# A change to a kernel

A Trainium2 kernel in raw Bass. Each change is traced through the code before it is run; then its result is given, and at the end why.

## The inputs

From the reference program:

~~~python
kernel_name = 'mk_seq_preln_d2_jaxref_r8_88e21c'
~~~

The reference program's inputs, by name, type and shape:

~~~text
L0_attn_x: float32 [16, 256, 128]
L0_attn_W1: float32 [128, 128]
L0_attn_b1: float32 [128]
L0_attn_W2: float32 [128, 16]
L0_attn_b2: float32 [16]
L0_attn_W3: float32 [128, 16]
L0_attn_b3: float32 [16]
L0_attn_A: float32 [128, 16]
L0_ffn_Wr: float32 [128, 9]
L0_ffn_Wg: float32 [9, 128, 352]
L0_ffn_Wu: float32 [9, 128, 352]
L0_ffn_Wd: float32 [9, 352, 128]
L1_attn_Wk: float32 [128, 128]
L1_attn_Wq: float32 [128, 128]
L1_attn_Wv: float32 [128, 128]
L1_attn_Wu: float32 [128, 128]
L1_attn_kln_w: float32 [8]
L1_attn_kln_b: float32 [8]
L1_attn_qln_w: float32 [8]
L1_attn_qln_b: float32 [8]
L1_ffn_centroids: float32 [64, 128]
L1_ffn_expert_biases: float32 [64]
L1_ffn_Ws_up: float32 [128, 64]
L1_ffn_Ws_down: float32 [64, 128]
L1_ffn_W_up: float32 [64, 128, 64]
L1_ffn_W_down: float32 [64, 64, 128]
~~~

## The kernel

This version passes the check below. Parts that the changes do not touch are left out, as marked.

~~~python
from contextlib import ExitStack
import concourse.bass as bass
from concourse import mybir
F32 = mybir.dt.float32
F32R = mybir.dt.float32r
BF16 = mybir.dt.bfloat16
I32 = mybir.dt.int32
ALU = mybir.AluOpType
ACT = mybir.ActivationFunctionType
AX = mybir.AxisListType
ds = bass.ds
P = 128
LN_EPS = 1e-5
BIG = 1.0e30
def apart(eng, passed):
    eng.sem_inc(passed, 1)
class Tickets:
    def __init__(self, eng, sem, base=0):
        self.eng, self.sem, self.base, self.n = eng, sem, base, 0
    def done(self, ins):
        ins.then_inc(self.sem, 1)
        self.n += 1
        return self.n
    def need(self, ticket):
        self.eng.wait_ge(self.sem, self.base + ticket)
    def link(self, ins):
        self.need(self.done(ins))
def bass_two_layers(nc, x, W1, b1, W2, b2, W3, b3, Wr, Wg, Wu, Wd, WkT, WqT, WvT, WuT, kln_w, kln_b, qln_w, qln_b,
                    cent, ebias, Ws_up, Ws_down, W_up, W_down, out):
    B, L, D = x.shape
    T = B * L
    NT = T // P
    N = W2.shape[1]
    M1 = D + 2 * N
    E1, _, I1 = Wg.shape
    JC = -(-I1 // P)
    IP = JC * P
    K1 = 2
    SUB = 4
    NPIECE = NT // SUB
    REG = T + P
# ... lines 42 to 48 left out
    with ExitStack() as ctx:
        def sb(name, shape, dt):
            return ctx.enter_context(nc.sbuf_tensor(name, shape, dt))
        def sem(name):
            return ctx.enter_context(nc.semaphore(name))
        ps = ctx.enter_context(nc.psum_tensor("ps", [P, 8, 512], F32))
        bank = [ps[:, i, :] for i in range(8)]
        x_res = sb("x_res", [P, NT, D], F32)
        ident = sb("ident", [P, P], F32)
        eps_c = sb("eps_c", [P, 1], F32)
        RT = 2 * SUB
        NR = NT // RT
# ... lines 61 to 70 left out
        def sb1(name, shape, dt):
            return first.enter_context(nc.sbuf_tensor(name, shape, dt))
# ... lines 73 to 75 left out
        mva = sb1("mva", [P, RT, 2], F32)
        lnva = sb1("lnva", [P, RT], F32)
        rstda = sb1("rstda", [P, RT], F32)
        stb = sb1("stb", [P, RT, 6], F32)
        mvb = sb1("mvb", [P, RT, 2], F32)
# ... lines 81 to 87 stand in the diff
        trif = sb1("trif", [P, P], F32)
        zrow = sb1("zrow", [P, P], F32)
        wr_s = sb1("wr_s", [P, E1], F32)
        rev9 = sb1("rev9", [P, RT, E1], F32)
        off9 = sb1("off9", [P, E1], F32)
# ... lines 93 to 100 stand in the diff
        lg = sb1("lg", [P, RT, E1], F32)
        r9 = sb1("r9", [P, 4, RT, E1], F32)
        r1 = sb1("r1", [P, 8, RT], F32)
        sel = sb1("sel", [P, RT, E1], BF16)
        pick = sb1("pick", [P, NT, K1, E1], F32)
        posf = sb1("posf", [P, NT, K1], F32)
        posi = sb1("posi", [P, 2, RT, K1], I32)
        base = sb1("base", [P, E1], F32)
        stg = sb1("stg", [P, E1 * I1], F32)
        stu = sb1("stu", [P, E1 * I1], F32)
        std = sb1("std", [P, E1 * JC * D], F32)
        wgh = sb1("wgh", [P, E1 * I1], F32R)
        wgl = sb1("wgl", [P, E1 * I1], F32R)
        wuh = sb1("wuh", [P, E1 * I1], F32R)
        wul = sb1("wul", [P, E1 * I1], F32R)
        wd2 = sb1("wd2", [P, E1 * JC, 2, D], F32R)
# ... lines 117 to 129 left out
        sp = mix.enter_context(nc.sbuf_tensor("sp", [P, 2, 3, SUB, D], F32))
# ... lines 131 to 147 left out
        def high(name, shape, dt):
            return ctx.enter_context(nc.sbuf_tensor(name, shape, dt, side="right"))
# ... lines 150 to 158 left out
        def sb2(name, shape, dt):
            return attn.enter_context(nc.sbuf_tensor(name, shape, dt))
        H = 16
        S = D // H
# ... lines 163 to 185 left out
        wuT = sb2("wuT", [P, D], F32)
# ... lines 187 to 228 left out
        small_in = sem("small_in")
        wg_in, wu_in, wd_in = sem("wg_in"), sem("wu_in"), sem("wd_in")
        w_hi, w_lo = sem("w_hi"), sem("w_lo")
        consts = sem("consts")
        pool_own, dve_own, act_own = sem("pool_own"), sem("dve_own"), sem("act_own")
        dve_passed, pool_passed = sem("dve_passed"), sem("pool_passed")
        mv1, rs1, xn1, tr1, tc1, zz1, zc1, sp1 = (sem(n) for n in (
            "ln1_stats", "ln1_rstd", "ln1_out", "ln1_T", "ln1_T_copied", "mix_z", "mix_z_copied", "mix_softplus"))
        mv2, rs2, xn2, tr2, tc2, lg2, df2, ex2, sl2, rk2, ps2 = (sem(n) for n in (
            "ln2_stats", "ln2_rstd", "ln2_out", "ln2_T", "ln2_T_copied", "r1_logits", "r1_diff", "r1_exp",
            "r1_sel", "r1_rank", "r1_pos"))
        scat = [sem("scat0"), sem("scat1")]
# ... lines 241 to 258 left out
            "ln4_stats", "ln4_rstd", "ln4_out", "ln4_T", "ln4_T_copied", "x4_parts", "r2_logits", "r2_copied", "r2_exp",
            "r2_weights", "r2_T", "r2_done"))
        u_up, u_cw, u_sg, u_h, u_hh, u_hl, u_dn, u_oT, u_y, u_T = (sem(n) for n in (
# ... lines 262 to 268 stand in the diff
                             "qk_spread", "v_spread"))
        c_T, c_qT, c_kT, c_S1, c_mx, c_nm, c_T2, c_q2, c_S2, c_P, c_PV, c_OT, c_F1, c_F2, c_F3, c_F4, c_F5, c_F6 = (
            sem(n) for n in ("qk_T", "q_T_copied", "k_T_copied", "scores_q", "row_max", "max_spread", "q2_T", "q2_T_copied",
                             "scores_k", "probs", "pv", "pv_copied", "att_T", "att_norm", "att_T2", "att_T2_copied",
                             "att_proj", "x3"))
        R1 = I1 - (JC - 1) * P
        QU = E1 * I1 // (NPIECE // 2 - 1)
        QC = E1 * JC // (NPIECE // 2 - 1)
        stv = std[:, :].rearrange("p (e j d) -> p e j d", e=E1, j=JC)
        stc = std[:, :].rearrange("p (c d) -> p c d", d=D)
        wdf = wd2[:, :, :, :].rearrange("p c h d -> p (c h d)")
        ACT_1, ACT_2, DVE_1, DVE_2 = 5, 1, 22, 28
        SCATTERED = 16 * RT * K1
        DVE_S, DVE_D = 4, 19
        c_q2d, c_kz, c_T3 = sem("q2_T_copied_dve"), sem("k_T_spread"), sem("k_T")
        act_own2, dve_own2 = sem("act_own2"), sem("dve_own2")
        k_first = sem("first_k_rows")
        dve_ln = sem("dve_ln")
# ... lines 287 to 292 stand in the diff
        def z_of(s):
            return ps[:, 2 + 2 * s:4 + 2 * s, 0:2 * M1].rearrange("p b (a m) -> p b a m", a=2)
        def tiles_of(eng, tile):
# ... lines 296 to 322 left out
        def over_both(w, c):
            return w[:, c, :, :].rearrange("p h s -> p (h s)").unsqueeze(1).broadcast_to([P, 2, D])
        def turns(turn, eng):
            for i in range(-3, B):
                turn(i, i // 2, i % 2, 0 <= i < B, 1 <= i <= B, -1 <= i < B - 1, -2 <= i < B - 2, -3 <= i < B - 3, i < B - 4)
# ... lines 328 to 340 stand in the diff
                          Wd[:, (JC - 1) * P:I1, :].rearrange("e p d -> p e d")).then_inc(wd_in, 16)
            def load_block(b, u):
                src = sp_.value_load(blk_src[0:1, ds(b, 1)], min_val=0, max_val=(E1 - 1) * REG + T)
                sp_.dma_start(xb[:, u, :], xs[ds(src, P), :]).then_inc(xb_in[u], 16)
            for u in range(4):
                sp_.sem_inc(ys_out[u], 16)
            def store_block(b, u):
                sp_.wait_ge(yb_r, b + 1)
                sp_.dma_start(ys[ds(b * P, P), :], yb[:, u, :]).then_inc(ys_out[u], 16)
            sp_.wait_ge(tails, 1)
            for e in range(E1):
                first_row = sp_.value_load(tail[0:1, e:e + 1], min_val=0, max_val=(E1 - 1) * REG + T)
                sp_.dma_start(xs[ds(first_row, P), :], zrow[:, :]).then_inc(tails_in, 16)
            sp_.wait_ge(list_ready, 1)
            for s in range(2):
                sp_.wait_ge(scat[s], SCATTERED * (NR // 2))
# ... lines 357 to 362 stand in the diff
            for j, w in enumerate((qln_w, kln_w, qln_b, kln_b)):
                sp_.dma_start(ln8[:, j, :], w.rearrange("(a n) -> a n", a=1).broadcast_to([P, S])).then_inc(c_in, 16)
            for b in range(4):
                sp_.wait_ge(xT_r, b + 1)
# ... lines 367 to 369 left out
            with sp_.Fori(1, NBLK // 4 - 1) as it:
                for u in range(4):
                    b = it * 4 + u
                    sp_.wait_ge(xT_r, b + 1)
# ... lines 374 to 377 left out
            for u in range(4):
                sp_.wait_ge(ys_out[u], 16 * (NBLK // 4 + 1))
            sp_.dma_start(shf[:, 0:F2], Ws_up).then_inc(sh_in, 16)
            sp_.dma_start(shf[0:F2, F2:F2 + D], Ws_down).then_inc(sh_in, 16)
            sp_.dma_start(cen_s[:, :], cent).then_inc(sh_in, 16)
            sp_.dma_start(ebi[:, :], ebias.rearrange("(a n) -> a n", a=1).broadcast_to([P, E2])).then_inc(sh_in, 16)
            PC = WC // D
            for c in range(NC):
                if c >= 2:
                    sp_.wait_ge(wd_done, c - 1)
                for q in range(PC):
                    pair = (c % (NC // 2)) * PC + q
                    dst = wst[:, c % 2, q * D:(q + 1) * D]
                    if c < NC // 2:
                        sp_.dma_start(dst.rearrange("p (two f) -> p two f", two=2),
                                      W_up[2 * pair:2 * pair + 2].rearrange("two d f -> d two f")).then_inc(w_in[c % 2], 16)
                    else:
                        sp_.dma_start(dst, W_down[2 * pair:2 * pair + 2].rearrange("two f d -> (two f) d")).then_inc(w_in[c % 2], 16)
            for p in range(2):
                sp_.sem_inc(o_out[p], 16)
            for t in range(T // TT):
                sp_.wait_ge(u_y, t + 1)
                sp_.dma_start(out_tok[:, t * SUB:(t + 1) * SUB, :], y4[:, t % 2, :, :]).then_inc(o_out[t % 2], 16)
            for p in range(2):
                sp_.wait_ge(o_out[p], 16 * ((T // TT) // 2 + 1))
        @block.gpsimd
        def _(pool):
            own = Tickets(pool, pool_own)
            own.done(pool.memset(ident[:, :], 0.0))
# ... lines 407 to 413 stand in the diff
                                         (prow[:, :], [[0, E1]], 1, 0), (iblk[:, :], [[1, NBLK]], 0, 0)):
                own.done(pool.iota(dst, pattern=pattern, base=b0, channel_multiplier=cm,
                                   allow_small_or_imprecise_dtypes=True))
            own.need(own.n)
            own.done(pool.affine_select(out=ident[:, :], in_=ident[:, :], compare_op=ALU.not_equal, fill=1.0,
                                        base=0, pattern=[[-1, P]], channel_multiplier=1))
# ... lines 420 to 442 stand in the diff
            own = Tickets(pool, pool_own, own.n)
            own.done(pool.memset(identb[:, :], 0.0))
# ... lines 445 to 469 left out
            def gather(b, p):
# ... lines 471 to 476 left out
                for u in range(2):
                    for c in range(K1):
                        pool.indirect_dma_start(
                            out=yg[:, 2 * p + u, c, :], out_offset=None, in_=ys,
                            in_offset=bass.IndirectOffsetOnAxis(ap=gps[:, p, u * K1 + c:u * K1 + c + 1], axis=0),
# ... lines 482 to 484 left out
            def p1_pool(b, p):
                pool.wait_ge(c_rq, b + 1)
                if b == 0:
                    for made in (c_n, pool_w, c_wb):
                        pool.sem_inc(made, 1)
                for n, c in ((2, 0),) if b == 0 else ((1, 1), (2, 0)):
                    cols = slice(c * D, (c + 1) * D)
                    pool.tensor_tensor(heads4(nq[:, 0, :, :], c), heads4(zs[:, p, :, :], c),
                                       rq[:, :, c * H:(c + 1) * H].unsqueeze(3).broadcast_to([P, 2, H, S]),
                                       op=ALU.mult).then_inc(c_n, 1)
                    pool.wait_ge(c_n, b * 2 + n)
                    pool.tensor_tensor(nq[:, 1, :, cols], nq[:, 0, :, cols], over_both(lnw, c), op=ALU.mult).then_inc(pool_w, 1)
                    pool.wait_ge(pool_w, b * 2 + n)
                    pool.tensor_tensor(nq[:, 0, :, cols], nq[:, 1, :, cols], over_both(lnb, c), op=ALU.add).then_inc(c_wb, 1)
            def p1_low(b, p):
# ... lines 500 to 505 left out
                for n, dst, c, o in ((2, qs, 0, 2 * S),) if b == 0 else ((1, ks, 1, S), (2, qs, 0, 2 * S)):
                    pool.wait_ge(c_nh, b * 2 + n)
                    apart(pool, pool_passed)
                    pool.tensor_tensor(dst[:, p, :, :, o:o + S], heads4(nq[:, 0, :, :], c),
                                       dst[:, p, :, :, 0:S].bitcast(F32), op=ALU.subtract).then_inc(c_lo, 1)
# ... lines 511 to 516 left out
            def parts(c, p, loads):
# ... lines 518 to 522 left out
                pool.tensor_tensor(wl[:, ds(c * WC, WC)], wst[:, p, :], wh[:, ds(c * WC, WC)].bitcast(F32),
                                   op=ALU.subtract).then_inc(wd_done, 1)
            def shared_parts():
                pool.wait_ge(sh_in, 16 * 4)
                for rows_, cols in ((slice(0, P), slice(0, F2)), (slice(0, F2), slice(F2, F2 + D))):
                    pool.tensor_copy(shh[rows_, cols], shf[rows_, cols]).then_inc(sh_done, 1)
                pool.wait_ge(sh_done, 2)
                for rows_, cols in ((slice(0, P), slice(0, F2)), (slice(0, F2), slice(F2, F2 + D))):
                    pool.tensor_tensor(shl[rows_, cols], shf[rows_, cols], shh[rows_, cols].bitcast(F32),
                                       op=ALU.subtract).then_inc(sh_done, 1)
            def expert_rows():
                pool.tensor_tensor(id64[:, :], ident[:, 0:E2], ident[:, E2:2 * E2], op=ALU.add).then_inc(d_const, 1)
# ... lines 535 to 538 left out
                pool.tensor_copy(selr[:, :, :], id64[:, :].unsqueeze(2).broadcast_to([P, E2, F2])).then_inc(d_const, 1)
# ... lines 540 to 556 left out
            def pool_tile(t, p, before, N, S):
                for u in range(1, NU, 2):
                    pool.wait_ge(u_hh, t * NU + u + 1)
                    apart(pool, pool_passed)
                    pool.tensor_tensor(hl4[:, u % 3, :], h4[:, u % 3, :], hh4[:, u % 3, :].bitcast(F32),
                                       op=ALU.subtract).then_inc(u_hlp, 1)
            tiles_of(pool, pool_tile)
# ... lines 564 to 576 stand in the diff
            def rstd_of(own, bufs, ready, stats, n):
                m, l, r = bufs
                act.wait_ge(stats, n + 1)
                own.link(act.activation(l[:, :], m[:, :, 1], ACT.Ln, bias=eps_c[:, 0:1]))
                act.activation(r[:, :], l[:, :], ACT.Exp, scale=-0.5).then_inc(ready, 1)
            def copy_T(dst, first_bank, ready, made, n, s):
# ... lines 583 to 627 stand in the diff
                act.activation(xbh[:, v, :], bank[0][:, 0:D], ACT.Copy).then_inc(xh_r, 1)
            def silu(b, v):
                act.wait_ge(gu_r, b + 1)
                act.activation(sg[:, v, :], bank[4 + v][:, 0:I1], ACT.Silu).then_inc(sg_r, 1)
            def h_hi(b, v):
                act.wait_ge(hT_r, b + 1)
                act.activation(hh[:, v, :], bank[2 + v][:, 0:IP], ACT.Copy).then_inc(hh_r, 1)
# ... lines 635 to 654 left out
            act.activation(wqh[:, :], wqkv[:, :], ACT.Copy).then_inc(c_w, 1)
            act.wait_ge(c_w, 4)
            act.wait_ge(c_const, 1)
            def x4_rstd(n, p):
                act.wait_ge(d_mv, n + 1)
                act.activation(lnv[:, p, :], mv[:, p, :, 1], ACT.Ln, bias=eps_c[:, 0:1]).then_inc(act_d, 1)
                act.wait_ge(act_d, n + 1)
                act.activation(rstd[:, p, :], lnv[:, p, :], ACT.Exp, scale=-0.5).then_inc(d_rs, 1)
            def x4_T(n, p):
                act.wait_ge(d_T, n + 1)
                act.activation(xnT4[:, :, :].rearrange("p k t -> p (k t)"), x4_bank(n)[:, :], ACT.Copy).then_inc(d_Tc, 1)
            def x4_exp(n, p):
                act.wait_ge(d_afc, n + 1)
                act.activation(g4[:, 0, :, :], af[:, :, :], ACT.Exp, scale=-1.0).then_inc(d_ex, 1)
            def x4_weights(n, p):
                act.wait_ge(d_cT, n + 1)
                act.activation(cwT[:, p, :], x4_bank(n)[:, :], ACT.Copy).then_inc(d_cw, 1)
            def act_turn(i, half, p, E, F, M, P1, G, A):
                if i == -3:
                    act.preload_act_table_set(TABLE)
                b1, b2 = i + 1, i + 2
                def exp(g):
                    if E:
# ... lines 678 to 680 left out
                        act.activation(pt[:, g % 2, 0:2, :, :].rearrange("p b j k -> p (b j k)"),
                                       ps[:, 0:2, :].rearrange("p b k -> p (b k)"), ACT.Exp).then_inc(c_P, 1)
# ... lines 683 to 783 left out
            def out_copy4(t, p):
                act.wait_ge(u_dn, (t + 1) * NU)
                act.activation(oT4[:, :], bank[5 + 2 * p][:, :], ACT.Copy).then_inc(u_oT, 1)
            def act_tile(t, p, before, N, S):
                for u in range(NU):
# ... lines 789 to 793 left out
                    if u == 7 and before is None:
                        act.wait_ge(c_F3, B)
                        act.activation(ooT[:, :, :], bank[7][:, 0:2 * P].rearrange("p (u t) -> p u t", u=2),
                                       ACT.Copy).then_inc(c_F4, 1)
# ... lines 798 to 812 left out
        def _(dve):
# ... lines 814 to 824 left out
            def round_stats(own, t0, ready, bufs):
# ... lines 826 to 829 left out
                apart(dve, dve_passed)
# ... lines 831 to 833 left out
            def normed(dst, t0, m, r, scaled, n, ready):
                dve.wait_ge(scaled, n + 1)
                for j in range(RT):
                    ins = dve.tensor_scalar(dst[:, j // SUB, j % SUB:j % SUB + 1, :], x_res[:, t0 + j:t0 + j + 1, :], m[:, j, 0:1],
# ... lines 838 to 843 stand in the diff
                own1, own2 = Tickets(dve, dve_own, k * DVE_1), Tickets(dve, dve_own2, (k - 1) * DVE_2)
                r = k - 1
                t1, t2 = k * RT, (k - 1) * RT
                def chosen_row(c):
                    return lg[:, :, :] if c == 0 else r9[:, 2, :, :]
                def routed(op):
                    if two:
                        own2.need(own2.n)
                        own2.done(op())
                def logits():
                    if two:
                        dve.wait_ge(lg2, 2 * r + 2)
                        own2.done(dve.tensor_copy(
                            lg[:, :, :].rearrange("p (b k) e -> p b k e", b=2),
                            ps[:, 6:8, 0:16 * SUB].rearrange("p b (k e) -> p b k e", e=16)[:, :, :, 0:E1]))
# ... lines 859 to 872 left out
                def selected():
                    if two:
                        dve.tensor_tensor(r1[:, 3, :], r1[:, 1, :], r1[:, 0, :], op=ALU.subtract).then_inc(df2, 1)
# ... lines 876 to 878 left out
                def one_plus():
                    if two:
                        dve.wait_ge(ex2, r + 1)
# ... lines 882 to 888 left out
                def ranked():
                    if two:
                        dve.wait_ge(rk2, r + 1)
                        own2.done(dve.tensor_tensor(
                            r9[:, 3, :, :], bank[6][:, 16 * SUB:16 * SUB + RT * E1].rearrange("p (k e) -> p k e", e=E1),
                            base[:, :].unsqueeze(1).broadcast_to([P, RT, E1]), op=ALU.add))
                def counted():
                    routed(lambda: dve.tensor_tensor(base[:, :], bank[6][:, 16 * SUB + RT * E1:16 * SUB + (RT + 1) * E1], base[:, :],
                                                     op=ALU.add))
                r18 = r9[:, 0:2, :, :].rearrange("p a t e -> p (a t e)").rearrange("p (t c e) -> p t c e", c=K1, e=E1)
                def placed():
                    routed(lambda: dve.tensor_tensor(r18, r9[:, 3, :, :].unsqueeze(2).broadcast_to([P, RT, K1, E1]),
                                                     pick[:, t2:t2 + RT, :, :], op=ALU.mult))
                def positions():
                    routed(lambda: dve.tensor_reduce(posf[:, t2:t2 + RT, :], r18, axis=AX.X, op=ALU.add))
                def rows_of_lists():
                    if two:
                        if r >= 2:
                            dve.wait_ge(scat[r % 2], SCATTERED * (r // 2))
# ... lines 908 to 919 stand in the diff
                        own1.done(dve.tensor_tensor(bc[:, half, :].rearrange("p (b a) n -> p b a n", a=2),
                                                    z_of(s)[:, :, :, D:D + N],
                                                    zc[:, half, :].rearrange("p (b a) n -> p b a n", a=2), op=ALU.mult))
                        own1.need(own1.n)
                        own1.done(dve.tensor_reduce(bcs[:, half], bc[:, half, :], axis=AX.X, op=ALU.add))
                def softplus(s):
                    if one:
                        dve.wait_ge(sp1, 2 * k + s + 1)
                        inner(s)
                        for b in range(2):
                            ins = dve.scalar_tensor_tensor(sp[:, s, 1, 2 * b:2 * b + 2, :], z_of(s)[:, b, :, 0:D], 0.0,
                                                           sp[:, s, 0, 2 * b:2 * b + 2, :], ALU.max, ALU.add)
                        ins.then_inc(zc1, 1)
# ... lines 933 to 937 left out
                def added(s, j, made):
                    if one:
                        own1.need(made)
                        t = t1 + s * SUB + j
                        own1.done(dve.scalar_tensor_tensor(
                            x_res[:, t:t + 1, :], sp[:, s, 2, j:j + 1, :], bcs[:, s * SUB + j:s * SUB + j + 1],
                            x_res[:, t:t + 1, :], ALU.mult, ALU.add))
                if two:
                    dve.wait_ge(dve_own, k * DVE_1)
                    apart(dve, dve_passed)
                    round_stats(own2, t2, mv2, (stb, mvb))
                if one:
                    if k > 0:
# ... lines 951 to 962 stand in the diff
                ordered(0)
                first_of(0)
# ... lines 965 to 967 left out
                equal_top(1)
                ordered(1)
# ... lines 970 to 975 stand in the diff
                inverse()
                added(0, 0, made)
                added(0, 1, made)
# ... lines 979 to 995 stand in the diff
            own.link(dve.tensor_tensor(q9[:, 0, :], base[:, :], off9[:, :], op=ALU.subtract))
            own.done(dve.tensor_scalar(cnti[:, :], q9[:, 0, :], float(P - 1), None, ALU.add))
            own.link(dve.tensor_tensor(q9[:, 1, :], base[:, :], prow[:, :], op=ALU.add))
            dve.tensor_copy(tail[:, :], q9[:, 1, :]).then_inc(tails, 1)
            own.link(dve.tensor_single_scalar(cnti[:, :], cnti[:, :], 7, ALU.logical_shift_right))
            own.link(dve.tensor_copy(nblk[:, :], cnti[:, :]))
            own.link(dve.tensor_copy(bend[:, 0:1], nblk[:, 0:1]))
# ... lines 1003 to 1023 left out
            own.link(dve.tensor_scalar(bf[:, 2, :], bf[:, 2, :], -float((E1 - 1) * REG), float((E1 - 1) * REG),
                                       ALU.mult, ALU.add))
            own.link(dve.tensor_tensor(bf[:, 1, :], bf[:, 1, :], bf[:, 2, :], op=ALU.add))
            own.done(dve.tensor_copy(blk_e[:, :], bf[:, 0, :]))
            dve.tensor_copy(blk_src[:, :], bf[:, 1, :]).then_inc(list_ready, 1)
            pk = pick[:, :, :, :].rearrange("p t c e -> p (t c) e")
            own.link(dve.tensor_tensor(gp9[:, :, :], pk, q9[:, 2, :].unsqueeze(1).broadcast_to([P, NT * K1, E1]),
                                       op=ALU.mult))
# ... lines 1032 to 1037 stand in the diff
                                  op=ALU.subtract).then_inc(xl_r, 1)
            def h_of(b, v):
                dve.wait_ge(sg_r, b + 1)
                dve.tensor_tensor(hb[:, v, 0:I1], sg[:, v, :], bank[6 + v][:, 0:I1], op=ALU.mult).then_inc(h_r, 1)
            def h_lo(b, v, first):
# ... lines 1043 to 1045 left out
                dve.tensor_tensor(hl[:, v, :], bank[2 + v][:, 0:IP], hh[:, v, :].bitcast(F32),
                                  op=ALU.subtract).then_inc(hl_r, 1)
# ... lines 1048 to 1076 left out
            def add_rows(b, p, loads):
                for u in range(2):
                    dve.wait_ge(yg_in[2 * p + u], loads)
                for c in range(K1):
                    for u in range(2):
# ... lines 1082 to 1084 left out
                        dve.scalar_tensor_tensor(x_res[:, t, :], yg[:, 2 * p + u, c:c + 1, :], wgt[:, t, c],
                                                 x_res[:, t, :], ALU.mult, ALU.add).then_inc(x2_half if c == 0 else x2_r, 1)
# ... lines 1087 to 1098 left out
            scale = 1.0 / float(S) ** 0.5
# ... lines 1100 to 1110 left out
            def routing(n, p):
# ... lines 1112 to 1122 left out
                def low():
# ... lines 1124 to 1172 left out
            def first_keys():
                cols = slice(D, 2 * D)
# ... lines 1175 to 1185 left out
            def dve_turn(i, half, p, E, F, M, P1, G, A):
                b1, b2 = i + 1, i + 2
# ... lines 1188 to 1222 left out
                if G:
                    b3 = i + 3
# ... lines 1225 to 1283 left out
            def e_h(t, u):
# ... lines 1285 to 1288 left out
                dve.tensor_tensor(h4[:, u % 3, :], sg4[:, u % 3, :], bank[3 + u % 2][:, :], op=ALU.mult).then_inc(u_h, 1)
            def e_lo(t, u):
# ... lines 1291 to 1294 left out
                dve.tensor_tensor(hl4[r, u % 3, :], h4[r, u % 3, :], hh4[r, u % 3, :].bitcast(F32),
                                  op=ALU.subtract).then_inc(u_hl, 1)
            def result(t, p, stored=0):
# ... lines 1298 to 1300 left out
                dve.tensor_tensor(y4[:, p, :, :], bank[6][:, :].rearrange("p (k d) -> p k d", k=SUB),
                                  x_res[:, ds(t * SUB, SUB), :], op=ALU.add).then_inc(u_y, 1)
            def last_attended(u):
                if u in (1, 4):
# ... lines 1305 to 1308 left out
                    dve.tensor_tensor(oo[:, u // 4, :].rearrange("p (h s) -> p h s", h=H), o[:, :, 0:S],
                                      rc[:, u // 4, :].unsqueeze(2).broadcast_to([P, H, S]), op=ALU.mult).then_inc(c_F2, 1)
                if u == 10:
                    dve.wait_ge(c_F5, B)
                    t = slice(2 * B - 2, 2 * B)
                    dve.tensor_tensor(x_res[:, t, :], bank[7][:, 0:2 * D].rearrange("p (u d) -> p u d", u=2),
                                      x_res[:, t, :], op=ALU.add).then_inc(c_F6, 1)
# ... lines 1316 to 1330 left out
            tiles_of(dve, dve_tile)
            e_lo(T // TT - 1, NU - 1)
            result(T // TT - 1, 1, T // TT // 2 - 1)
# ... lines 1334 to 1369 stand in the diff
                    pe.matmul(o[:, 0:RT * E1], tri[:, :], sel[:, :, :].rearrange("p t e -> p (t e)"), start=True, stop=False,
                              skip_group_check=True)
                    for j in range(RT):
                        first, last = j + 1, RT + 1
                        ins = pe.matmul(o[:, first * E1:last * E1].rearrange("p (t e) -> p t e", e=E1), ones[:, :],
# ... lines 1375 to 1385 stand in the diff
                if b > 0:
                    pe.wait_ge(xl_r, b)
                pe.transpose(bank[0][:, 0:P], xb[:, u, :], ident[:, :]).then_inc(xT_r, 1)
            def expert_of(b):
                return pe.value_load(blk_e[0:1, b:b + 1], min_val=0, max_val=E1 - 1)
            def up(b, v, e):
                pe.wait_ge(xl_r, b + 1)
                for o, hi, lo in ((bank[4 + v], wgh, wgl), (bank[6 + v], wuh, wul)):
                    w = ds(e * I1, I1)
                    pe.matmul(o[:, 0:I1], xbh[:, v, :], hi[:, w], start=True, stop=False)
                    pe.matmul(o[:, 0:I1], xbh[:, v, :], lo[:, w], start=False, stop=False)
                    ins = pe.matmul(o[:, 0:I1], xbl[:, v, :], hi[:, w], start=False, stop=True)
                ins.then_inc(gu_r, 1)
            def h_T(b, v):
                pe.wait_ge(h_r, b + 1)
                for j in range(JC):
                    ins = pe.transpose(bank[2 + v][:, j * P:(j + 1) * P], hb[:, v, j * P:(j + 1) * P], ident[:, :])
# ... lines 1403 to 1408 stand in the diff
                for j in range(JC):
                    r = min(P, I1 - j * P)
                    both = wdf[0:r, ds(e * (JC * 2 * D) + j * 2 * D, 2 * D)]
                    hi = wdf[0:r, ds(e * (JC * 2 * D) + j * 2 * D, D)]
                    pe.matmul(o, hh[0:r, v, j * P:(j + 1) * P], both, start=j == 0, stop=j == JC - 1, skip_group_check=True)
                    ins = pe.matmul(o[:, 0:D], hl[0:r, v, j * P:(j + 1) * P], hi, start=False, stop=j == JC - 1,
# ... lines 1415 to 1422 stand in the diff
            for b in range(NBLK + 2):
                if b + 1 < NBLK:
# ... lines 1425 to 1453 left out
            def pe_turn(i, half, p, E, F, M, P1, G, A):
                b1, b2 = i + 1, i + 2
# ... lines 1456 to 1463 left out
                def scores_k(g):
                    if E:
# ... lines 1466 to 1471 left out
                        for c in range(2):
                            o = bank[c].rearrange("p (j k) -> p j k", j=2)
                            pe.matmul(o[:, :, 0:P], identb[:, :], msk[:, 1, 0:2, :], start=True, stop=False,
                                      skip_group_check=True)
                            for j in range(2):
                                pe.matmul(o[:, j, :], kz[:, p, g, 2 * c + j, 0:P], q2T[:, g, :], start=False, stop=True,
                                          skip_group_check=True)
# ... lines 1479 to 1485 left out
                def scores_q(g):
                    if M:
# ... lines 1488 to 1498 left out
                        for c in range(2):
                            o = bank[f + 1 + c].rearrange("p (j k) -> p j k", j=4)
                            pe.matmul(o[:, 1:4:2, :], identb[:, :], msk[:, 0, 0:2, :], start=True, stop=False,
                                      skip_group_check=True)
# ... lines 1503 to 1628 left out
            def e_up(t, p, u):
# ... lines 1630 to 1639 left out
                if u == 0:
                    o, hi, lo = bank[0][0:F2, :], shh[:, 0:F2], shl[:, 0:F2]
                else:
                    c = slice((u - 1) * P, u * P)
                    o, hi, lo = bank[u % 3][:, :], wh[:, c], wl[:, c]
# ... lines 1645 to 1653 left out
            def e_down(t, p, u):
# ... lines 1655 to 1657 left out
                if u == 0:
                    r, hi, lo = slice(0, F2), shh[0:F2, F2:F2 + D], shl[0:F2, F2:F2 + D]
                else:
                    c = slice(E2 * F2 + (u - 1) * D, E2 * F2 + u * D)
                    r, hi, lo = slice(0, P), wh[:, c], wl[:, c]
# ... lines 1663 to 1734 left out
    for i, (shape, dtype) in enumerate(_OUTS):
# ... lines 1736 to 1741 left out
~~~

## The check

Each version is built for the chip and then run in the instruction-level simulator with its race detector on. The run must end, and the outputs must be finite and agree with the reference within bounds. A version can fail by a data race, a semaphore race, a deadlock, NaN or inf, wrong values, a read of memory that it has not written, or a refusal by the build. The simulator fills memory that was never written with NaN and refuses most reads of bytes that still belong to an earlier tile.

## Change 1, to the kernel above

~~~diff
--- before.py
+++ after.py
@@ -81,7 +81,8 @@
         lnvb = sb1("lnvb", [P, RT], F32)
         rstdb = sb1("rstdb", [P, RT], F32)
         w123 = sb1("w123", [P, M1], F32)
-        bias = sb1("bias", [P, 2, M1], F32)
+        bias = sb1("bias", [P, M1], F32)
+        nba = sb1("nba", [P, M1], F32)
         tri = sb1("tri", [P, P], BF16)
         ones = sb1("ones", [P, P], BF16)
         row0 = sb1("row0", [P, P], F32)
@@ -93,8 +94,7 @@
         prow = sb1("prow", [P, E1], F32)
         iblk = sb1("iblk", [P, NBLK], F32)
         xn = sb1("xn", [P, 2, SUB, D], F32)
-        xm = sb1("xm", [P, 2, SUB, D], F32)
-        xo = sb1("xo", [P, 2, RT, D], F32)
+        xo = sb1("xo", [P, 3, RT, D], F32)
         bc = sb1("bc", [P, RT, N], F32)
         zc = sb1("zc", [P, RT, N], F32)
         bcs = sb1("bcs", [P, RT], F32)
@@ -262,7 +262,7 @@
             "e_up", "e_weight", "e_silu", "e_h", "e_hh", "e_hl", "e_down", "e_outT", "e_y", "e_out_T"))
         c_in, c_const, c_w = sem("c_in"), sem("c_const"), sem("c_w")
         act_c, dve_c1, dve_cf = sem("act_c"), sem("dve_c1"), sem("dve_cf")
-        xo_r = sem("rows_copied")
+        nb1 = sem("ln1_bias")
         c_mv, c_rs, c_xn, c_xT, c_xh, c_xl, c_z, c_zs, c_cen, c_sq, c_vs, c_rq, c_n, c_wb, c_nh, c_lo, c_dup, c_vp = (
             sem(n) for n in ("ln3_stats", "ln3_rstd", "ln3_out", "ln3_T", "ln3_T_hi", "ln3_T_lo", "qkv", "qkv_copied",
                              "qk_centred", "qk_squares", "qk_vars", "qk_rstd", "qk_scaled", "qk_affine", "qk_hi", "qk_lo",
@@ -287,6 +287,14 @@
         pool_w, act_c2, dve_nm = sem("pool_w"), sem("act_c2"), sem("dve_nm")
         u_hlp = sem("e_hl_pool")
         pool_h, u_sg0 = sem("pool_h"), sem("e_silu_shared")
+        def weight_piece(piece):
+            third = piece % 3
+            if piece < 6:
+                cols = slice(third * QU, (third + 1) * QU)
+                src, hi, lo, arrived = ((stg, wgh, wgl, wg_in), (stu, wuh, wul, wu_in))[piece // 3]
+                return src[:, cols], hi[:, cols], lo[:, cols], arrived, 1
+            cols = slice(third * QC, (third + 1) * QC)
+            return stc[:, cols, :], wd2[:, cols, 0, :], wd2[:, cols, 1, :], wd_in, JC
         def rounds(turn):
             for k in range(NR + 1):
                 turn(k, k < NR, k > 0)
@@ -328,13 +336,15 @@
         block = ctx.enter_context(nc.Block())
         @block.sync
         def _(sp_):
-            for i in range(4):
-                n = NT // 4
+            def load_x(i):
+                n = NT // NR
                 sp_.dma_start(x_res[:, i * n:(i + 1) * n, :], x_tok[:, i * n:(i + 1) * n, :]).then_inc(x_in[i], 16)
-                if i == 0:
-                    sp_.wait_ge(small_in, 16 * 10)
-            for dst, src, arrived in ((stg, Wg, wg_in), (stu, Wu, wu_in)):
-                sp_.dma_start(dst[:, :].rearrange("p (e i) -> p e i", e=E1), src.rearrange("e d i -> d e i")).then_inc(arrived, 16)
+            load_x(0)
+            sp_.dma_start(stg[:, :].rearrange("p (e i) -> p e i", e=E1), Wg.rearrange("e d i -> d e i")).then_inc(wg_in, 16)
+            load_x(1)
+            sp_.dma_start(stu[:, :].rearrange("p (e i) -> p e i", e=E1), Wu.rearrange("e d i -> d e i")).then_inc(wu_in, 16)
+            load_x(2)
+            load_x(3)
             for j in range(JC - 1):
                 sp_.dma_start(stv[:, :, j, :], Wd[:, j * P:(j + 1) * P, :].rearrange("e p d -> p e d")).then_inc(wd_in, 16)
             sp_.dma_start(stv[0:R1, :, JC - 1, :],
@@ -357,6 +367,7 @@
             sp_.wait_ge(tails_in, 16 * E1)
             for b in range(4):
                 load_block(b, b)
+            sp_.wait_ge(w_lo, 9)
             for j, w in enumerate((WqT, WkT, WvT)):
                 sp_.dma_start(wqkv[:, j * D:(j + 1) * D], w).then_inc(c_in, 16)
             sp_.dma_start(wuT[:, :], WuT).then_inc(c_in, 16)
@@ -407,7 +418,7 @@
             own.done(pool.memset(trif[:, :], 1.0))
             own.done(pool.memset(eps_c[:, :], LN_EPS))
             own.done(pool.memset(zrow[:, :], 0.0))
-            own.done(pool.memset(row0[:, :], 0.0))
+            own.done(pool.memset(row0[0:1, :], 1.0))
             own.done(pool.memset(ones[:, :], 1.0))
             for dst, pattern, cm, b0 in ((rev9[:, :, :], [[0, RT], [-1, E1]], 0, E1), (off9[:, :], [[REG, E1]], 0, 0),
                                          (base[:, :], [[REG, E1]], 0, 0),
@@ -420,23 +431,22 @@
             own.done(pool.affine_select(out=trif[:, :], in_=trif[:, :], compare_op=ALU.is_gt, fill=0.0,
                                         base=0, pattern=[[1, P]], channel_multiplier=-1))
             own.need(own.n)
-            own.done(pool.memset(row0[0:1, :], 1.0))
-            own.need(own.n)
             pool.tensor_copy(tri[:, :], trif[:, :]).then_inc(consts, 1)
             def scatter_round(r):
                 pool.wait_ge(ps2, r + 1)
-                pool.wait_ge(xo_r, 2 * r + 2)
+                pool.wait_ge(xn2, 2 * r + 2)
                 apart(pool, pool_passed)
                 for j in range(RT):
                     for c in range(K1):
                         pool.indirect_dma_start(
                             out=xs, out_offset=bass.IndirectOffsetOnAxis(ap=posi[:, r % 2, j, c:c + 1], axis=0),
-                            in_=xo[:, r % 2, j, :], in_offset=None).then_inc(scat[r % 2], 16)
+                            in_=xo[:, r % 3, j, :], in_offset=None).then_inc(scat[r % 2], 16)
             for r in range(NR):
                 scatter_round(r)
             pool.wait_ge(tails, 1)
             pool.memset(hb[:, :, :], 0.0).then_inc(consts, 1)
             pool.wait_ge(gp_r, 1)
+            pool.wait_ge(w_lo, 9)
             pool.wait_ge(tails_in, 16 * E1)
             for s in range(2):
                 pool.wait_ge(scat[s], SCATTERED * (NR // 2))
@@ -564,13 +574,10 @@
         @block.scalar
         def _(act):
             TABLE = "natural_log_exp_and_others"
+            for o, src in ((0, b1), (D, b2), (D + N, b3)):
+                act.dma_start(bias[0:1, o:o + src.shape[0]], src.rearrange("(a n) -> a n", a=1)).then_inc(small_in, 16)
             for o, src in ((0, W1), (D, W2), (D + N, W3)):
                 act.dma_start(w123[:, o:o + src.shape[1]], src).then_inc(small_in, 16)
-            for r in range(2):
-                for o, src in ((0, b1), (D, b2), (D + N, b3)):
-                    n = src.shape[0]
-                    act.dma_start(bias[:, r, o:o + n],
-                                  src.rearrange("(a n) -> a n", a=1).broadcast_to([P, n])).then_inc(small_in, 16)
             act.dma_start(wr_s[:, :], Wr).then_inc(small_in, 16)
             act.preload_act_table_set(TABLE)
             act.wait_ge(consts, 1)
@@ -583,45 +590,61 @@
                 act.wait_ge(made, 2 * n + s + 1)
                 act.activation(dst[:, s, :, :].rearrange("p k d -> p (k d)"), bank[first_bank + s][:, :],
                                ACT.Copy).then_inc(ready, 1)
-            def w_high(k, arrived, n, src, hi):
+            def w_high(piece):
+                src, hi, _, arrived, n = weight_piece(piece)
                 act.wait_ge(arrived, 16 * n)
                 act.activation(hi, src, ACT.Copy).then_inc(w_hi, 1)
             def act_round(k, one, two):
                 own1, own2 = Tickets(act, act_own, k * ACT_1), Tickets(act, act_own2, (k - 1) * ACT_2)
                 r = k - 1
-                cols, chunks = slice(r * QU, r * QU + QU), slice(r * QC, r * QC + QC)
+                def scaled(s):
+                    for j in range(s * SUB, s * SUB + SUB):
+                        ins = act.activation(xn[:, s, j % SUB, :], x_res[:, k * RT + j, :], ACT.Identity,
+                                             scale=rstda[:, j:j + 1], bias=nba[:, j:j + 1])
+                    ins.then_inc(xn1, 1)
+                def softplus(s):
+                    act.wait_ge(zz1, 2 * k + s + 1)
+                    own1.link(act.activation(sp[:, s, 0, :, :].rearrange("p (b a) d -> p b a d", a=2), z_of(s)[:, :, :, 0:D],
+                                             ACT.Abs))
+                    act.activation(zc[:, s * SUB:(s + 1) * SUB, :].rearrange("p (b a) n -> p b a n", a=2),
+                                   z_of(s)[:, :, :, D + N:M1], ACT.Copy)
+                    own1.link(act.activation(sp[:, s, 1, :, :], sp[:, s, 0, :, :], ACT.Exp, scale=-1.0))
+                    act.activation(sp[:, s, 0, :, :], sp[:, s, 1, :, :], ACT.Ln, bias=1.0).then_inc(sp1, 1)
+                def second_weight():
+                    act.wait_ge(df2, r + 1)
+                    act.activation(r1[:, 4, :], r1[:, 3, :], ACT.Exp).then_inc(ex2, 1)
                 if two:
                     rstd_of(own2, (mvb, lnvb, rstdb), rs2, mv2, r)
                 if one:
                     rstd_of(own1, (mva, lnva, rstda), rs1, mv1, k)
+                if k == 0:
+                    w_high(0)
+                    w_high(1)
+                elif one:
+                    act.wait_ge(nb1, k)
+                    scaled(0)
                 if two:
                     copy_T(xmT, 6, tc2, tr2, r, 0)
                     copy_T(xmT, 6, tc2, tr2, r, 1)
                 if one:
+                    if two:
+                        scaled(1)
                     copy_T(xnT, 0, tc1, tr1, k, 0)
                     copy_T(xnT, 0, tc1, tr1, k, 1)
+                    softplus(0)
+                if two:
+                    second_weight()
                 if one:
-                    for s in range(2):
-                        act.wait_ge(zz1, 2 * k + s + 1)
-                        own1.link(act.activation(sp[:, s, 0, :, :].rearrange("p (b a) d -> p b a d", a=2), z_of(s)[:, :, :, 0:D],
-                                                 ACT.Abs))
-                        act.activation(zc[:, s * SUB:(s + 1) * SUB, :].rearrange("p (b a) n -> p b a n", a=2),
-                                       z_of(s)[:, :, :, D + N:M1], ACT.Copy)
-                        own1.link(act.activation(sp[:, s, 1, :, :], sp[:, s, 0, :, :], ACT.Exp, scale=-1.0))
-                        act.activation(sp[:, s, 0, :, :], sp[:, s, 1, :, :], ACT.Ln, bias=1.0).then_inc(sp1, 1)
+                    softplus(1)
                     assert own1.n == ACT_1, own1.n
                 if two:
-                    act.wait_ge(df2, r + 1)
-                    act.activation(r1[:, 4, :], r1[:, 3, :], ACT.Exp).then_inc(ex2, 1)
-                    if r >= 2:
-                        act.wait_ge(scat[r % 2], SCATTERED * (r // 2))
-                    for s in range(2):
-                        act.activation(xo[:, r % 2, s * SUB:(s + 1) * SUB, :], xm[:, s, :, :], ACT.Copy).then_inc(xo_r, 1)
                     assert own2.n == ACT_2, own2.n
-                if one and two:
-                    w_high(k, wg_in, 1, stg[:, cols], wgh[:, cols])
-                    w_high(k, wu_in, 1, stu[:, cols], wuh[:, cols])
-                    w_high(k, wd_in, JC, stc[:, chunks, :], wd2[:, chunks, 0, :])
+                if k == 0:
+                    for piece in range(2, 6):
+                        w_high(piece)
+                if k == 1:
+                    for piece in range(6, 9):
+                        w_high(piece)
             rounds(act_round)
             def x_hi(b, v):
                 act.wait_ge(xT_r, b + 1)
@@ -838,6 +861,10 @@
                                             r[:, j:j + 1], ALU.subtract, ALU.mult)
                     if j % SUB == SUB - 1:
                         ins.then_inc(ready, 1)
+            def w_low(piece):
+                src, hi, lo, _, _ = weight_piece(piece)
+                dve.wait_ge(w_hi, piece + 1)
+                dve.tensor_tensor(lo, src, hi.bitcast(F32), op=ALU.subtract).then_inc(w_lo, 1)
             def wide(v):
                 return v.unsqueeze(2).broadcast_to([P, RT, E1])
             def dve_round(k, one, two):
@@ -908,12 +935,6 @@
                         own2.need(own2.n)
                         apart(dve, dve_passed)
                         dve.tensor_copy(posi[:, r % 2, :, :], posf[:, t2:t2 + RT, :]).then_inc(ps2, 1)
-                        assert own2.n == DVE_2, own2.n
-                def w_low(src, hi, low, n):
-                    if k >= 2:
-                        dve.wait_ge(w_hi, (r - 1) * 3 + n + 1)
-                        dve.tensor_tensor(low, src, hi.bitcast(F32), op=ALU.subtract).then_inc(w_lo, 1)
-                cols, chunks = slice((r - 1) * QU, r * QU), slice((r - 1) * QC, r * QC)
                 def inner(s):
                     if one:
                         half = slice(s * SUB, (s + 1) * SUB)
@@ -951,12 +972,20 @@
                         dve.wait_ge(x_in[k], 16)
                     round_stats(own1, t1, mv1, (sta, mva))
                 if two:
-                    normed(xm, t2, mvb, rstdb, rs2, r, xn2)
-                if one:
+                    if r >= 3:
+                        dve.wait_ge(scat[(r - 3) % 2], SCATTERED * ((r - 3) // 2 + 1))
+                        apart(dve, dve_passed)
+                    normed(xo[:, r % 3, :, :].rearrange("p (s j) d -> p s j d", s=2), t2, mvb, rstdb, rs2, r, xn2)
+                if k == 0:
                     normed(xn, t1, mva, rstda, rs1, k, xn1)
-                w_low(stg[:, cols], wgh[:, cols], wgl[:, cols], 0)
-                w_low(stu[:, cols], wuh[:, cols], wul[:, cols], 1)
-                w_low(stc[:, chunks, :], wd2[:, chunks, 0, :], wd2[:, chunks, 1, :], 2)
+                    w_low(0)
+                    w_low(1)
+                elif one:
+                    dve.wait_ge(rs1, k + 1)
+                    dve.scalar_tensor_tensor(nba[:, 0:RT], mva[:, :, 0], -1.0, rstda[:, :], ALU.mult, ALU.mult).then_inc(nb1, 1)
+                if k == 1:
+                    for piece in range(2, 6):
+                        w_low(piece)
                 logits()
                 top(0)
                 equal_top(0)
@@ -970,6 +999,11 @@
                 first_of(1)
                 picked(1)
                 selected()
+                ranked()
+                counted()
+                placed()
+                positions()
+                rows_of_lists()
                 softplus(0)
                 one_plus()
                 made = times_x(0)
@@ -979,17 +1013,11 @@
                 both_weights()
                 added(0, 2, made)
                 added(0, 3, made)
-                ranked()
                 softplus(1)
-                counted()
                 made = times_x(1)
-                placed()
-                added(1, 0, made)
-                added(1, 1, made)
-                positions()
-                added(1, 2, made)
-                added(1, 3, made)
-                rows_of_lists()
+                for j in range(SUB):
+                    added(1, j, made)
+                assert not two or own2.n == DVE_2, own2.n
                 assert not one or own1.n == DVE_1, own1.n
             rounds(dve_round)
             own = Tickets(dve, dve_own2, NR * DVE_2)
@@ -1032,6 +1060,10 @@
             own.link(dve.tensor_reduce(gpf[:, :], gp9[:, :, :], axis=AX.X, op=ALU.add))
             own.link(dve.tensor_tensor(gpf[:, :], posf[:, :, :].rearrange("p t c -> p (t c)"), gpf[:, :], op=ALU.subtract))
             dve.tensor_copy(gpi[:, :], gpf[:, :]).then_inc(gp_r, 1)
+            for s in range(2):
+                dve.wait_ge(scat[s], SCATTERED * (NR // 2))
+            for piece in range(6, 9):
+                w_low(piece)
             def x_lo(b, v):
                 dve.wait_ge(xh_r, b + 1)
                 dve.tensor_tensor(xbl[:, v, :], bank[0][:, 0:D], xbh[:, v, :].bitcast(F32),
@@ -1334,36 +1366,47 @@
         @block.tensor
         def _(pe):
             pe.wait_ge(consts, 1)
-            def transposed(src, first_bank, s, made, n, done):
+            def transposed(rows_of, first_bank, s, made, n, done):
                 pe.wait_ge(made, 2 * n + s + 1)
                 for j in range(SUB):
-                    ins = pe.transpose(bank[first_bank + s][:, j * P:(j + 1) * P], src[:, s, j, :], ident[:, :])
+                    ins = pe.transpose(bank[first_bank + s][:, j * P:(j + 1) * P], rows_of(j), ident[:, :])
                 ins.then_inc(done, 1)
             def biases():
                 for b in range(4):
-                    pe.matmul(bank[2 + b][:, 0:2 * M1], row0[:, :], bias[:, :, :].rearrange("p a m -> p (a m)"),
-                              start=True, stop=False, skip_group_check=True)
+                    pe.matmul(bank[2 + b][:, 0:2 * M1].rearrange("p (a m) -> p a m", a=2), row0[0:1, :],
+                              bias[0:1, :].unsqueeze(1).broadcast_to([1, 2, M1]), start=True, stop=False, skip_group_check=True)
             def pe_round(k, one, two):
                 r = k - 1
-                if two:
-                    for s in range(2):
-                        transposed(xm, 6, s, xn2, r, tr2)
-                for s in range(2):
+                def turned_first(s):
                     if one:
-                        transposed(xn, 0, s, xn1, k, tr1)
+                        transposed(lambda j: xn[:, s, j, :], 0, s, xn1, k, tr1)
+                def turned_second(s):
+                    if two:
+                        transposed(lambda j: xo[:, r % 3, s * SUB + j, :], 6, s, xn2, r, tr2)
+                def logits(s):
                     if two:
                         pe.wait_ge(tc2, 2 * r + s + 1)
                         for j in range(SUB):
                             ins = pe.matmul(bank[6 + s][:, j * 16:j * 16 + E1], xmT[:, s, j, :], wr_s[:, :],
                                             start=True, stop=True)
                         ins.then_inc(lg2, 1)
-                for s in range(2):
+                def mixed(s):
                     if one:
                         pe.wait_ge(tc1, 2 * k + s + 1)
                         for j in range(SUB):
                             ins = pe.matmul(bank[2 + 2 * s + j // 2][:, (j % 2) * M1:(j % 2 + 1) * M1], xnT[:, s, j, :],
                                             w123[:, :], start=False, stop=True, skip_group_check=True)
                         ins.then_inc(zz1, 1)
+                turned_second(0)
+                turned_second(1)
+                turned_first(0)
+                logits(0)
+                logits(1)
+                turned_first(1)
+                if k == 0:
+                    pe.wait_ge(small_in, 16 * 7)
+                    biases()
+                mixed(0)
                 if two:
                     pe.wait_ge(sl2, r + 1)
                     o = bank[6][:, 16 * SUB:16 * SUB + (RT + 1) * E1]
@@ -1375,11 +1418,10 @@
                                         sel[:, j, :].unsqueeze(1).broadcast_to([P, last - first, E1]), start=False,
                                         stop=j == RT - 1, skip_group_check=True)
                     ins.then_inc(rk2, 1)
+                mixed(1)
                 if k + 1 < NR:
                     pe.wait_ge(zc1, 2 * k + 2)
                     biases()
-            pe.wait_ge(small_in, 16 * 10)
-            biases()
             rounds(pe_round)
             def x_T(b, u, loads):
                 pe.wait_ge(xb_in[u], 16 * loads)
@@ -1403,6 +1445,8 @@
                 ins.then_inc(hT_r, 1)
             def down(b, v, e):
                 pe.wait_ge(hl_r, b + 1)
+                if b == 0:
+                    pe.wait_ge(w_lo, 9)
                 if b > 0:
                     pe.wait_ge(yb_r, b)
                 o = bank[1][:, 0:2 * D]
@@ -1415,8 +1459,8 @@
                                     skip_group_check=True)
                 ins.then_inc(y_r, 1)
             pe.wait_ge(consts, 2)
-            pe.wait_ge(w_hi, 3 * (NR - 1))
-            pe.wait_ge(w_lo, 3 * (NR - 1))
+            pe.wait_ge(w_hi, 9)
+            pe.wait_ge(w_lo, 6)
             pe.wait_ge(list_ready, 1)
             x_T(0, 0, 1)
             expert = {0: expert_of(0)}
~~~

### Trace

1. The diff in order.
   - `bias` shrinks to [P, M1] and `nba` [P, M1] is added. `xm` goes and `xo` gets 3 slots.
   - Semaphore `xo_r` is replaced by `nb1`.
   - `weight_piece` numbers 9 pieces over `stg`, `stu`, `stc`.
   - SP interleaves x and weight loads, and waits `w_lo` 9 before `wqkv`.
   - Pool writes only row 0 of `row0`, waits `xn2` instead of `xo_r`, reads `xo[:, r % 3]`, and waits `w_lo` 9.
   - ACT loads three one-row biases, takes over `scaled` for k ≥ 1, and reorders its round.
   - DVE normalises straight into `xo`, makes `nba`, moves the ranking ahead of softplus, and does pieces 6 to 8 late.
   - PE uses K=1 bias matmuls, a new order in the round, and waits `w_lo` 9 in `down`.

2. Shapes. `bank[0][:, 0:P]` is the transpose of `xb` and is read as `0:D`, so D = 128. `QU` divides by `NPIECE // 2 - 1`. `NPIECE // 2` equals NR, and thirds require NR = 4, which matches four `x_in` parts. RT is 8. Old `xm` + `xo` were 4096 + 8192 bytes per partition; new `xo` is 12288. `bias` + `nba` equals the old `bias`. Space is unchanged. `nba[:, 0:RT]` needs M1 ≥ 8, and M1 = 128 + 2N.

3. Does `small_in` still reach its count? Three biases, three W and `wr_s` make 7, and PE waits `16 * 7` before its first bias, `mixed` and router matmuls. The wait is for the full total, so shared increments cannot mislead it.

4. Bias matmul: `row0[0:1, :]` by `bias[0:1, :]` broadcast to [1, 2, M1]. K is 1 and both operands start at partition 0. The output is 2·M1 columns in one bank. The row is written by `memset(row0[0:1, :], 1.0)`, and an `own.need(own.n)` stands before the copy that raises `consts`, so the removed wait is not missed. The bias sum is the same.

5. `nba` and `rstda`. Round 0: DVE runs `normed(xn, ...)`, leaving `xn1` at 2. Round 1: DVE waits `rs1` 2, writes `nba`, and `nb1` becomes 1. ACT waits `nb1` ≥ 1 and reads `rstda`, `nba` and x_res tiles 8 to 15. The ACT read of its own Exp output is covered, since `nb1` follows `rs1`, which completes with Exp. `x_in[1]` was waited by DVE before its statistics, hence before `nb1`. Round 3 uses `nb1` 3 and `xn1` 7 and 8. Is `nba` overwritten too early? DVE's wait for `rs1` k+1 is met by an ACT Exp behind the previous `scaled` calls in a strict FIFO. The arithmetic is x·rstd + (−mean·rstd), the same value.

6. `xn1` has two incrementing engines. DVE gives 1 and 2; ACT's 3 comes only after `nb1`, which DVE issues later. The sets are ordered. Slot reuse: ACT's round k−1 `copy_T` waited `tr1` before `scaled` rewrites `xn`. Is `x_res` updated while ACT still reads it? `added(0, ...)` follows `sp1`, and ACT issues that after both `scaled` calls.

7. `xo` slots: r = 0, 1, 2, 3 use 0, 1, 2, 0. At r = 3 DVE waits `scat[0]` ≥ SCATTERED. Could round 2's increments on the same semaphore meet it while round 0 is partly in flight? Round 2 scatters need `ps2` 3, and for r = 2 `rows_of_lists` first waits `scat[0]` at SCATTERED·1. Round 2 therefore starts only after round 0 landed in full, and the count has one meaning. Pool reads `xo` after `xn2` 2r+2, which covers both halves.

8. Deadlock, round 1. DVE raises `mv2`, `mv1`, `xn2`, `nb1`, then runs `w_low` 2 to 5, needing `w_hi` 3 to 6; ACT did those at the end of round 0. ACT runs `scaled(0)`, `copy_T` on `tr2`, `scaled(1)`, then `copy_T` on `tr1`. PE does both second transposes, the first transpose for s = 0, logits on `tc2`, then the first transpose for s = 1, whose `xn1` 4 follows `tr2` only. `mixed(0)` needs `tc1` 3, which ACT gives. The ranking needs `sl2`: DVE reaches it after `lg2` with no softplus wait among the printed calls before it. `ranked()` waits `rk2`, given before `mixed(1)`. ACT's `second_weight` needs `df2`, already issued. `softplus(1)` needs `mixed(1)`, which needs only `sl2` and `tc1`. No cycle. Round 4 has only the second half and closes likewise.

9. PSUM. Ranking writes bank 6 after `sl2`, behind DVE's read of the logits. `mixed(1)` writes banks 4 and 5 while DVE reads bank 6 or z in banks 2 and 3. The next transpose into bank 6 waits `xn2`, behind `counted`. Banks 0 and 1 are rewritten after `xn1`, which ACT raises after copying them. Biases wait `zc1` 2k+2, after all z reads.

10. Tickets. ACT: 1 in `rstd_of`, 2 per softplus, so 5. Second set: 1. DVE's calls are permuted, not added or removed; the assert on DVE_2 moves to the end. `routed` waits every ticket so far, so `placed` and `positions` see their inputs. `placed` now writes `r9[:, 0:2]` before `both_weights`; that body is left out, and the visible weight path works in `r1`.

11. Softplus buffers: can ACT overwrite `sp` while `times_x(1)` of the last round reads it? ACT's next softplus needs `zz1`, from `tc1`, `xn1` and `nb1`, which DVE issues after `times_x(1)`. It is ordered.

12. Weights. `w_lo` is 2 after round 0, 6 after round 1, 9 after `gp_r`. PE waits `w_hi` 9 and `w_lo` 6: gate and up parts are pieces 0 to 5. The down parts wait 9 at b = 0, and DVE reaches 9 before any `x_lo`, needing only the scatters. `std` now lives longer. SP's `wqkv` and Pool's gather and later memsets wait for `w_lo` 9. `load_block` and the `hb` memset come earlier. Their allocation is left out; `wgh` and `wd2`, in the same `first` scope as `std`, are live with them, so that scope cannot yet have been reused for them.

13. Legality. ACT `Identity` takes [P, 1] scale and bias pointers; the Trainium skill's ScalarE page has identity-type fillers in every set. `scalar_tensor_tensor` has equal 2-D operands in SBUF.

14. No printed line yields a fault. The riskiest new access is DVE's write of `xo` slot 0 at r = 3 against the round 0 scatter; `dve.wait_ge(scat[(r - 3) % 2], ...)`, with the round 2 gate in `rows_of_lists`, closes it. What remains uncertain is the hidden allocation and the hidden bodies in the router. The forecast is a pass.

Verdict before the run: it passes the check (chance of passing: 80 in 100).

### Result

The version passed the check.

## Why change 1 passed

A near version failed with a data race:

~~~text
RaceCondition: Single-core race (core 0)
WRITE(wuT) without proper synchronization with prior op READ(std) which is DVE instruction #381, but this WRITE is only synchronized with DVE instructions through #374. The current op is SDMA packets on HWDGE queue of SP (qSPDynamicHW) engines 0,1,2,3,4,5,6,7,8,9,10,11,12,13,14,15 (#25 on engine 0).
Prior Instruction I-5143 : DVE TensorTensor wait:S[w_hi]>=9 out=[dt.float32r@wd2_set+4736:[[6912, 128], [256, 9], [1, 128]]] in=[dt.float32@std_set+2304:[[3456, 128], [1, 1152]], dt.float32@wd2_set+4608:[[6912, 128], [256, 9], [1, 128]]] op=AluOpType.subtract  update:S[w_lo]++1
[cut]
~~~

From that version to this one:

~~~diff
--- before.py
+++ after.py
@@ -368,4 +368,5 @@
             for b in range(4):
                 load_block(b, b)
+            sp_.wait_ge(w_lo, 9)
             for j, w in enumerate((WqT, WkT, WvT)):
                 sp_.dma_start(wqkv[:, j * D:(j + 1) * D], w).then_inc(c_in, 16)
~~~

Piece 8 is now subtracted late. After `gp_r` and the two `scat` waits, DVE runs `w_low` for pieces 6 to 8, which read `std` through `stc`. SP then loads `wqkv` and `wuT`, and the message shows that `wuT` shares bytes with `std`. The rule, from the message and the code, is that a write into reused bytes must be ordered after every earlier read of them, here through DVE's last read of `std`. `sp_.wait_ge(w_lo, 9)` does that: 2 increments in round 0, 4 in round 1 and 3 late make 9, all from DVE, which is in order.

The near version lacks only this line. Its message names DVE #381, with `wait:S[w_hi]>=9`, input `std_set+2304` and output `wd2_set+4736`. `QC` is 9, so piece 8 starts at chunk 18: 18 × 128 = 2304 in `std`, and 18 × 256 + 128 = 4736 in `wd2`. SP's `wuT` write was ordered only through DVE #374. SP's other waits before that load, on `tails`, `list_ready`, `scat` and `tails_in`, do not follow that subtraction. The kernel before the change finished its `w_low` calls inside `rounds(dve_round)`, ahead of `list_ready`, so that wait protected `std` there.

On a chip. No chip run of this version is shown, and a pass in the simulator leaves that open.

The trace in hindsight. The forecast was right. Step 12 decided it: it saw that `std` lives longer and closed `wqkv` with `w_lo` 9, though it never named `wuT`, which the same wait covers.

Two statements in step 12 are false. "needing only the scatters": each late `w_low` also waits `w_hi`, at 7, 8 and 9, which ACT supplies in round 1. "so that scope cannot yet have been reused": SP issues the `wuT` load over `std` before its block loop, while `wgh` and `wd2` still serve the experts, so live neighbours do not protect `std`.

The pass settles, for the checker, the doubts about `load_block`, the `hb` memset and the hidden router bodies. Step 10 on `both_weights` and step 12 on allocation rested on left-out lines. Step 14 ranked the `xo` slot as riskiest; the near run points to `std`.

To carry over. When the last read of a staging buffer moves later, list every write (DMA, memset or compute) into tensors that reuse its bytes, and check that each issuing queue waits for the count of that last read or for one that follows it; live neighbours in the same scope prove nothing.
